# A change to a kernel

A Trainium2 kernel in raw Bass. Each change is traced through the code before it is run; then its result is given, and at the end why.

## The inputs

From the reference program:

~~~python
kernel_name = 'mk_xattn_ffn_d2_seqx_r8_36dc61'
~~~

The reference program's inputs, by name, type and shape:

~~~text
x: float32 [4, 256, 256]
ctx_512: float32 [4, 256, 64]
L0_xattn_Wq: float32 [64, 64]
L0_xattn_Wk: float32 [64, 64]
L0_xattn_gamma_raw: float32 []
L0_ffn_norm1_w: float32 [256]
L0_ffn_norm2_w: float32 [256]
L0_ffn_wq: float32 [256, 2048]
L0_ffn_wk: float32 [256, 512]
L0_ffn_wv: float32 [256, 512]
L0_ffn_wo: float32 [2048, 256]
L0_ffn_gate_w: float32 [256, 8]
L0_ffn_w1: float32 [8, 256, 512]
L0_ffn_w3: float32 [8, 256, 512]
L0_ffn_w2: float32 [8, 512, 256]
L1_ffn_ln1_w: float32 [256]
L1_ffn_wq: float32 [256, 2048]
L1_ffn_wk: float32 [256, 512]
L1_ffn_wv: float32 [256, 512]
L1_ffn_wo: float32 [2048, 256]
L1_ffn_ln2_w: float32 [256]
L1_ffn_gate_w: float32 [256, 8]
L1_ffn_w1: float32 [8, 256, 1024]
L1_ffn_w2: float32 [8, 1024, 256]
L1_ffn_w3: float32 [8, 256, 1024]
~~~

## The kernel

This version passes the check below. Parts that the changes do not touch are left out, as marked.

~~~python
from contextlib import ExitStack
import numpy as np
import concourse.bass as bass
from concourse import mybir
F32 = mybir.dt.float32
I32 = mybir.dt.int32
U32 = mybir.dt.uint32
BF16 = mybir.dt.bfloat16
F32R = mybir.dt.float32r
ALU = mybir.AluOpType
ACT = mybir.ActivationFunctionType
AX_X = mybir.AxisListType.X
P = 128
NB, S, D = 4, 256, 256
CD = 64
NT = NB * S // P
KB = D // P
TS = S // P
EPS = 1e-5
TOPK_SIM = int(S * 0.3)
ROUNDS = -(-TOPK_SIM // 8)
GH, GD = 4, 16
XKV, XG, XD = 8, 4, 8
XV = XD + 1
XR = 64
# ... lines 26 to 32 stand in the diff
XW = D + 1
NXS = (NE + 1) * NB * S // P
QW, KW = 2048, 512
OB = QW // P
WK0, WV0, WO0 = KB * QW, KB * (QW + KW), KB * (QW + 2 * KW)
WA = WO0 + OB * D
PIECE = KB * 2 * KW
PIECES = (WK0, 0, PIECE, WO0, WO0 + PIECE)
class Layer:
    def __init__(self, n, heads, kv, f, rope, act, a_at, m_at, x_at, k0, k_at, v_at):
        self.n, self.heads, self.kv, self.rope, self.act = n, heads, kv, rope, act
        self.first = {"A": (-1,), "M": (-1,), "X": (-1,), "K": k0, "V": (0, 1)}
        self.later = {"A": (a_at,), "M": (m_at,), "X": (x_at,), "K": k_at, "V": v_at}
        self.hd = QW // heads
        self.units = heads // 2
        self.kunits = kv // 2
        self.scale = float(1.0 / np.sqrt(self.hd))
        self.chunks = f // CF
        self.steps = self.chunks * NSLOT
    def due(self, job, c, n=0):
        return self.first[job][n] if c == 0 else (c - 1) * self.units + self.later[job][n]
# ... lines 54 to 61 stand in the diff
    c[:, C_ID:C_ID + P] = np.eye(P)
    c[:, C_TRI:C_TRI + P] = np.triu(np.ones((P, P)), 1)
    c[:, C_ONE:C_ONE + P] = 1.0
    c[:, C_MASK + P:C_MASK + 2 * P] = np.triu(np.full((P, P), NEG), 1)
    half = P // 2
    freq = (np.float32(1.0) / np.float32(1000000.0) ** (np.arange(0, P, 2, dtype=np.float32) / np.float32(P)))
    ang = (np.arange(S, dtype=np.float32)[:, None] * freq.astype(np.float32)[None, :]).astype(np.float32).T
    c[:, C_COS:C_COS + S] = np.concatenate([np.cos(ang)] * 2)
    c[:half, C_SIN:C_SIN + S] = np.sin(ang)
    c[half:, C_SIN:C_SIN + S] = -np.sin(ang)
    part = np.zeros(XR, np.int64)
    part[:len(PARTS_K) * XD] = np.repeat(PARTS_K, XD)
# ... lines 74 to 85 stand in the diff
        sp.dma_start(g["wraw"][:, at:at + PIECE], g["wa_in"][layer][:, at:at + PIECE]).then_inc(g["wa_loaded"][p], 16)
def tile_stats(nc, g, source, tile):
    at = slice(tile, tile + 1) if isinstance(tile, int) else bass.ds(tile, 1)
    return nc.vector.bn_stats(g["stat"][:, at, :].rearrange("p o s -> p (o s)"),
                              g[source][:, at, :].rearrange("p o d -> p (o d)"))
class Norm:
    def __init__(self, nc, g, sem, tag, source, mode, weight=None, banks=()):
# ... lines 93 to 98 left out
        self.first = NT + {"ln": 1, "rms": 3, "ln+rms": 4}[mode]
        self.scaled = self.first + {"ln": 1, "rms": 0, "ln+rms": 3}[mode]
        self.end = self.scaled + NT
        if mode == "ln+rms":
            self.kept = sem(f"{tag}_kept")
    def rows(self, tile):
        return self.scaled + tile + 1
    def pool(self, pool):
        qd, con, nc = self.g["qd"], self.g["con"], self.nc
        n = 2 if self.mode == "ln+rms" else 1
        pool.wait_ge(self.steps, self.first)
        nc.gpsimd.tensor_tensor(qd[:, 2:2 + n, :], qd[:, 0:n, :],
                                con[:, C_HALF:C_HALF + n * NT].rearrange("p (n t) -> p n t", n=n),
                                ALU.pow).then_inc(self.powed, 1)
    def vector(self, dve):
        nc, g, mode, steps = self.nc, self.g, self.mode, self.steps
        mv, qd, xn, src = (g[k] for k in ("mv", "qd", "xn", self.source))
# ... lines 116 to 119 left out
        if mode == "rms":
            nc.vector.tensor_tensor(qd[:, 6, :], mean, mean, ALU.mult).then_inc(steps, 1)
            dve.wait_ge(steps, n + 1)
            nc.vector.tensor_tensor(qd[:, 7, :], qd[:, 6, :], var, ALU.add).then_inc(steps, 1)
            dve.wait_ge(steps, n + 2)
            nc.vector.tensor_scalar(qd[:, 0, :], qd[:, 7, :], EPS, None, ALU.add).then_inc(steps, 1)
        else:
            nc.vector.tensor_scalar(qd[:, 0, :], var, EPS, None, ALU.add).then_inc(steps, 1)
        if mode == "ln+rms":
# ... lines 129 to 133 left out
            nc.vector.tensor_scalar(qd[:, 1, :], qd[:, 7, :], EPS, None, ALU.add).then_inc(steps, 1)
# ... lines 135 to 151 left out
        for t in range(NT):
            if shift is None:
                nc.vector.tensor_scalar(xn[:, t, :], src[:, t, :], qd[:, scale, t:t + 1], None, ALU.mult).then_inc(steps, 1)
            else:
                nc.vector.tensor_scalar(xn[:, t, :], src[:, t, :], qd[:, scale, t:t + 1], qd[:, shift, t:t + 1],
                                        ALU.mult, ALU.add).then_inc(steps, 1)
    def tensor(self, pe):
        for q in range(NT // 4):
            pe.wait_ge(self.steps, self.rows(4 * q + 3))
            for k in range(KB):
                for j in range(4):
                    mm = self.nc.tensor.transpose(self.g["bank"][self.banks[q * KB + k]][:, j * P:(j + 1) * P],
                                                  self.g["xn"][:, 4 * q + j, k * P:(k + 1) * P],
                                                  self.g["con"][:, C_ID:C_ID + P])
                mm.then_inc(self.turned, 1)
# ... lines 167 to 174 left out
    def keep(self, act, free, value):
        if self.mode == "ln+rms":
            qd = self.g["qd"]
            act.wait_ge(self.steps, self.end)
# ... lines 179 to 225 left out
    at = slice(PIECES[p], PIECES[p] + PIECE)
# ... lines 227 to 229 left out
    at = slice(PIECES[p], PIECES[p] + PIECE)
    engine.tensor_tensor(g["wlo"][:, at], g["wraw"][:, at], high_weights(g, PIECES[p], PIECE).bitcast(F32), ALU.subtract).then_inc(g["w_lo"][p], 1)
def front_phase(nc, g, sem, scratch, lay):
    x, y, con, sm, bank, mv, wgt = (g[k] for k in ("x", "y", "con", "sm", "bank", "mv", "wgt"))
# ... lines 234 to 241 left out
    ring = Ring(lay)
# ... lines 243 to 258 left out
    if lay.n == 0:
# ... lines 260 to 269 left out
        loaded = sem("g_loaded")
# ... lines 271 to 289 left out
    junk = scratch(f"{tag}_junk", [P, D])
# ... lines 291 to 293 left out
    logit = scratch(f"{tag}_logit", [P, NT, NE])
    best = scratch(f"{tag}_best", [P, NT, 8])
    arg = scratch(f"{tag}_arg", [P, NT, 8], U32)
    argf = scratch(f"{tag}_argf", [P, NT, 2])
    hot = [scratch(f"{tag}_hot{k}", [P, NT, NE]) for k in range(2)]
    both = scratch(f"{tag}_both", [P, NT, NE])
    held = scratch(f"{tag}_held", [P, NT + 1, NE])
    pos = scratch(f"{tag}_pos", [P, TS, NE])
    mine = scratch(f"{tag}_mine", [P, 2 * TS, NE])
# ... lines 303 to 317 stand in the diff
    sent_rows = sem(f"{tag}_sent_rows")
    ids_in = sem(f"{tag}_ids_in")
    y_turned = sem(f"{tag}_y_turned")
    pick2 = sem(f"{tag}_pick2")
    slot_ok = sem(f"{tag}_slot_ok")
    sent = g["sent"][lay.n]
    count_mm = sem(f"{tag}_count_mm")
# ... lines 325 to 331 left out
    rows = sem(f"{tag}_rows")
# ... lines 333 to 359 left out
    with nc.Block() as block:
        @block.sync
        def _(sp):
            if lay.n == 0:
                sp.dma_start(wqk, g["wqk_in"]).then_inc(loaded, 16)
                sp.dma_start(ctx_t, g["ctx_t_in"]).then_inc(loaded, 16)
                sp.dma_start(sm[:], g["small_in"]).then_inc(x_in, 16)
                sp.dma_start(x[:], g["x_in"]).then_inc(x_in, 16)
                sp.dma_start(con[:], g["const_in"]).then_inc(con_in, 16)
                load_pieces(sp, g, 0)
                sp.wait_ge(zeroed, 2)
                for n in range(2):
                    sp.dma_start(g["xs_dram"][n].rearrange("(t p) d -> p t d", p=P),
                                 zero.rearrange("p (o d) -> p o d", o=1).to_broadcast([P, NXS, XW])).then_inc(g["filled"][n], 16)
            sp.wait_ge(q_full[ring.bank("Q", G - 1)], ring.uses("Q", G - 1) + 1)
            sp.dma_start(g["ring"][:, 0:CHUNK_W], g["wm_in"][lay.n][0]).then_inc(g["ring_loaded"][lay.n], 16)
# ... lines 376 to 378 left out
        def _(pe):
# ... lines 380 to 383 left out
            def turn_output(b):
                ps = enter("Y", b)
                pe.wait_ge(w_rd, b + 1)
                for k in range(KB):
                    for t in range(TS):
                        mm = nc.tensor.transpose(ps[:, k * S + t * P:k * S + (t + 1) * P], y[:, b * TS + t, k * P:(k + 1) * P], ident)
                mm.then_inc(q_full[ring.bank("Y", b)], 1)
            def logits(b):
# ... lines 392 to 394 left out
                for t in range(TS):
                    for k in range(KB):
                        w = W_G + (lay.n * KB + k) * NE
                        mm = nc.tensor.matmul(ps[:, t * NE:(t + 1) * NE], yTr[:, k, t * P:(t + 1) * P], sm[:, w:w + NE],
                                              start=(k == 0), stop=(k == KB - 1))
                mm.then_inc(q_full[ring.bank("L", b)], 1)
            def ranks(b):
# ... lines 402 to 408 left out
                if b == NB - 1:
                    nc.tensor.matmul(psS[0][:, 0:NE], ones, held[:, NT, :], start=True, stop=True).then_inc(count_mm, 1)
            def similarities():
                pe.wait_ge(loaded, 32)
                for h in range(2):
                    nc.tensor.matmul(psQ[h][:], wqk, ctx_t[:, h * 2 * S:(h + 1) * 2 * S], start=True, stop=True).then_inc(qk_mm, 1)
                for b in range(NB):
                    pe.wait_ge(qk_sb, 2 * (b // 2 + 1))
                    for t in range(TS):
                        mm = nc.tensor.matmul(bank[1 + b][:, t * S:(t + 1) * S], qk[:, 0, b * S + t * P:b * S + (t + 1) * P],
                                              qk[:, 1, b * S:(b + 1) * S], start=True, stop=True)
                    mm.then_inc(sim_mm, 1)
                pe.wait_ge(con_in, 16)
            def turn_graph(b):
                ps = enter("A", b)
                pe.wait_ge(pick, PICKS * (b + 1))
                for t in range(TS):
                    for k in range(TS):
                        mm = nc.tensor.transpose(ps[:, k * S + t * P:k * S + (t + 1) * P],
                                                 left[b % 2][:, t * S + k * P:t * S + (k + 1) * P], ident)
                mm.then_inc(q_full[ring.bank("A", b)], 1)
            def turn_rows(b):
                ps = enter("X", b)
                pe.wait_ge(rows, TS * (b + 1))
                for k in range(KB):
                    for t in range(TS):
                        mm = nc.tensor.transpose(ps[:, k * S + t * P:k * S + (t + 1) * P], xr[:, t, k * P:(k + 1) * P], ident)
                mm.then_inc(q_full[ring.bank("X", b)], 1)
            def project(job, b, columns, first):
# ... lines 438 to 444 left out
                for i in range(columns // P):
                    for k in range(KB):
                        at = (WK0 + k * KW if job[0] == "K" else k * QW) + first + i * P
                        for wp, xp in TERMS:
                            mm = nc.tensor.matmul(ps[:, i * S:(i + 1) * S], weights(wp, at, P), yb[b % 2][xp][:, k, :],
                                                  start=(k == 0 and wp + xp == 0), stop=(k == KB - 1 and wp == 1))
                mm.then_inc(q_full[ring.bank(*job)], 1)
# ... lines 452 to 455 left out
            def value_rows(b, t):
                ps = enter("V", b, t)
                for k in range(KB):
                    for wp, xp in TERMS:
                        mm = nc.tensor.matmul(ps[:], yb[b % 2][xp][:, k, t * P:(t + 1) * P],
                                              weights(wp, WV0 + k * KW, KW),
                                              start=(k == 0 and wp + xp == 0), stop=(k == KB - 1 and wp == 1))
                mm.then_inc(q_full[ring.bank("V", b, t)], 1)
            def scores(u):
# ... lines 465 to 467 left out
                for i in range(2):
# ... lines 469 to 472 left out
                    for r, (c0, n, _) in enumerate(PARTS):
# ... lines 474 to 478 left out
                        mm = nc.tensor.matmul(psS[i][:, c0:c0 + n], lhs, rhs, start=True, stop=True)
                    mm.then_inc(s_mm, 1)
            def turn(u):
                pe.wait_ge(p_ok, 2 * (u + 1))
                for i in range(2):
                    if u >= 1:
                        pe.wait_ge(t_sb, 2 * u - 1 + i)
                    for j in range(3):
                        mm = nc.tensor.transpose(psT[i][:, j * P:(j + 1) * P], pr[u % 3][:, i, j * P:(j + 1) * P], ident)
                    mm.then_inc(t_mm, 1)
            def values(u):
# ... lines 490 to 503 left out
                for i in range(2):
# ... lines 505 to 507 left out
                    mm = nc.tensor.matmul(o[:, P:2 * P], v[b % 2][:, 1, kv * hd:(kv + 1) * hd], prT[u % 2][:, i, 2 * P:3 * P],
                                          start=False, stop=True)
                mm.then_inc(o_mm, 1)
            def output(u):
# ... lines 512 to 518 left out
                for t in range(TS):
                    for i in range(HB):
                        c = at * HB + i
                        for wp, xp in TERMS:
                            mm = nc.tensor.matmul(psW[:, t * D:(t + 1) * D], oT[u % 3][xp][:, i * S + t * P:i * S + (t + 1) * P],
# ... lines 524 to 526 left out
                mm.then_inc(out_mm, 1)
# ... lines 528 to 702 left out
        def _(pool):
# ... lines 704 to 747 left out
            def send(b):
                if b >= 1:
                    pool.wait_ge(sent, b * 2 * TS * 16)
                for k in range(2):
                    first = C_TOK + k * NT + b * TS
# ... lines 753 to 759 left out
                for k in range(2):
                    for t in range(TS):
                        i = k * TS + t
                        nc.gpsimd.indirect_dma_start(
                            g["xs_dram"][lay.n], bass.IndirectOffsetOnAxis(ap=slot[:, b, i:i + 1], axis=0),
                            xd[k][:, t, :], None).then_inc(sent, 16)
            if lay.n == 0:
                pool.wait_ge(con_in, 16)
                nc.gpsimd.memset(zero[:, 0:D], 0.0).then_inc(zeroed, 1)
                nc.gpsimd.tensor_copy(zero[:, D:XW], con[:, C_DUM:C_DUM + 1]).then_inc(zeroed, 1)
                pool.wait_ge(stats, 2 * NT + 1)
                nc.gpsimd.tensor_tensor(gq[:, 1, :], gq[:, 0, :], con[:, C_HALF:C_HALF + NT], ALU.pow).then_inc(rstd, 1)
# ... lines 772 to 774 left out
            nc.gpsimd.tensor_tensor(coef[:, 10:12, :], coef[:, 0:5:4, :],
                                    con[:, C_HALF:C_HALF + 2 * TS].rearrange("p (n t) -> p n t", n=2), ALU.pow).then_inc(chain, 1)
# ... lines 777 to 799 left out
        def _(dve):
            cos = con[:, C_COS:C_COS + S].rearrange("p (o s) -> p o s", o=1)
            sin = con[:, C_SIN:C_SIN + S].rearrange("p (o s) -> p o s", o=1)
            def row_stats():
# ... lines 804 to 810 left out
                nc.vector.tensor_scalar(gq[:, 0, :], gmv[:, :, 1], EPS, None, ALU.add).then_inc(stats, 1)
            def row_scales():
                dve.wait_ge(gate, 1)
                nc.vector.tensor_scalar(gam[:, 1:2], gam[:, 0:1], -1.0, 1.0, ALU.mult, ALU.add).then_inc(stats, 1)
# ... lines 815 to 821 left out
                nc.vector.tensor_scalar(gq[:, 4, :], gq[:, 2, :], 1.0, None, ALU.add).then_inc(stats, 1)
# ... lines 823 to 848 left out
            def mix(b):
# ... lines 850 to 853 left out
                nc.vector.scalar_tensor_tensor(out=xg, in0=psQ[j][:], scalar=gam[:, 2:3], in1=xg,
                                               op0=ALU.mult, op1=ALU.add).then_inc(q_free[j], 1)
                dve.wait_ge(q_free[j], ring.uses("A", b) + 1)
                nc.vector.scalar_tensor_tensor(out=xb, in0=left[b % 2], scalar=gam[:, 2:3], in1=xg,
                                               op0=ALU.mult, op1=ALU.add).then_inc(mixed, 1)
# ... lines 859 to 875 left out
            def first_coefficients():
# ... lines 877 to 879 left out
                nc.vector.tensor_scalar(c[0], var, EPS, None, ALU.add).then_inc(chain, 1)
# ... lines 881 to 885 left out
                nc.vector.tensor_scalar(c[4], c[3], EPS, None, ALU.add).then_inc(chain, 1)
# ... lines 887 to 903 left out
            def take(*job):
# ... lines 905 to 910 left out
                if lay.rope:
# ... lines 912 to 915 left out
                    nc.vector.tensor_tensor(dest(job), ps, cos.to_broadcast([P, 2, S]), ALU.mult).then_inc(taken, 1)
                    nc.vector.tensor_tensor(rot[m % 2][0:h], ps[h:P], sin[h:P].to_broadcast([h, 2, S]), ALU.mult).then_inc(taken, 1)
# ... lines 918 to 948 left out
            def add_output(b):
# ... lines 950 to 952 left out
                nc.vector.tensor_tensor(yt, yt, psW[:], ALU.add).then_inc(w_rd, 1)
            def top_two(b):
                j, n, at = ring.bank("L", b), PICK2 * b, slice(b * TS, (b + 1) * TS)
                dve.wait_ge(q_full[j], ring.uses("L", b) + 1)
                nc.vector.tensor_copy(logit[:, at, :].rearrange("p t e -> p (t e)"), psQ[j][:, 0:TS * NE]).then_inc(q_free[j], 1)
# ... lines 958 to 967 left out
                iota = con[:, C_IOTA:C_IOTA + NE].rearrange("p (o e) -> p o e", o=1).to_broadcast([P, TS, NE])
                for k in range(2):
                    nc.vector.tensor_tensor(hot[k][:, at, :], iota, argf[:, at, k:k + 1].to_broadcast([P, TS, NE]),
                                            ALU.is_equal).then_inc(pick2, 1)
                dve.wait_ge(pick2, n + 7)
                nc.vector.tensor_tensor(both[:, at, :], hot[0][:, at, :], hot[1][:, at, :], ALU.add).then_inc(pick2, 1)
                if b == 0:
                    dve.wait_ge(cleared, 1)
                for i in range(TS):
                    t = b * TS + i
                    dve.wait_ge(pick2, n + 8 + i)
                    nc.vector.tensor_tensor(held[:, t + 1, :], held[:, t, :], both[:, t, :], ALU.add).then_inc(pick2, 1)
            def places(b):
                j, at = ring.bank("R", b), slice(b * TS, (b + 1) * TS)
                dve.wait_ge(q_full[j], ring.uses("R", b) + 1)
                base = con[:, C_EROW:C_EROW + NE].rearrange("p (o e) -> p o e", o=1).to_broadcast([P, TS, NE])
                nc.vector.tensor_tensor(pos, psQ[j][:, 0:TS * NE].rearrange("p (t e) -> p t e", t=TS), base, ALU.add).then_inc(q_free[j], 1)
# ... lines 985 to 988 left out
                nc.vector.tensor_reduce(slotf, mine, AX_X, ALU.add).then_inc(placed, 1)
                dve.wait_ge(placed, 3 * (b + 1))
                nc.vector.tensor_copy(slot[:, b, :], slotf).then_inc(slot_ok, 1)
            def slots():
                n = 0
                def then(ins):
                    nonlocal n
# ... lines 996 to 1017 stand in the diff
                then(nc.vector.tensor_tensor(gap[:, 0, :], best[:, :, 1], best[:, :, 0], ALU.subtract))
                then(nc.vector.tensor_tensor(gap[:, 1, :], gap[:, 0, :], r3, ALU.mult))
                dve.wait_ge(exp_ok, 1)
                then(nc.vector.tensor_scalar(gap[:, 2, :], wgt[:, 2, :], 1.0, None, ALU.add))
                then(nc.vector.reciprocal(wgt[:, 0, :], gap[:, 2, :]))
                then(nc.vector.tensor_tensor(wgt[:, 1, :], wgt[:, 2, :], wgt[:, 0, :], ALU.mult))
# ... lines 1024 to 1077 left out
def key_rows(nc, g, sem, scratch):
    con = g["con"]
    rep = [scratch(f"k_rep{i}", [P, XKV * S]) for i in range(2)]
    part = [scratch(f"k_part{i}", [P, XKV * S // 2]).bitcast(BF16) for i in range(2)]
    loaded = [sem(f"k_loaded{i}") for i in range(2)]
# ... lines 1083 to 1085 left out
    def fetch(sp, b):
        if b >= 2:
            sp.wait_ge(left, 2 * (b - 1))
        sp.dma_start(rep[b % 2], g["ctx_rep_in"][b]).then_inc(loaded[b % 2], 16)
# ... lines 1090 to 1093 left out
    def scalar(act, n):
        b = n // 2
        act.wait_ge(loaded[b % 2], 16 * (b // 2 + 1))
# ... lines 1097 to 1101 left out
    def vector(dve, n):
# ... lines 1103 to 1105 left out
        nc.vector.scalar_tensor_tensor(out=part[b % 2] if n % 2 else rep[b % 2], in0=part[b % 2], scalar=mask, in1=rep[b % 2],
                                       op0=ALU.mult, op1=ALU.add).then_inc(left, 1)
    return fetch, store, scalar, vector
def expert_phase(nc, g, sem, scratch, lay):
    con, sm, bank, ring, acc, x, y, wgt = (g[k] for k in ("con", "sm", "bank", "ring", "rows", "x", "y", "wgt"))
    tag, NS, C = f"e{lay.n}", lay.steps, lay.chunks
    ident = con[:, C_ID:C_ID + P]
    up = [scratch(f"{tag}_up{i}", [P, CF]) for i in range(2)]
    hid = [scratch(f"{tag}_hid{i}", [P, CF]) for i in range(2)]
    hidT = [scratch(f"{tag}_hidT{i}", [P, CF // P, P]) for i in range(2)]
    xsT = scratch(f"{tag}_xsT", [P, NSLOT, KB, P])
    home = scratch(f"{tag}_home", [P, NSLOT], U32)
    spare = scratch(f"{tag}_spare", [P, NSLOT])
    FB = CF // P
# ... lines 1120 to 1132 left out
    stored = sem(f"{tag}_stored")
    loaded, row_in, got = g["ring_loaded"][lay.n], g["row_in"], g["got"]
    psH, psT, psD, psX = bank[0:2], bank[2:4], bank[4:6], bank[6:8]
    planes = [g["ring"][:, k * NT * D:(k + 1) * NT * D].rearrange("p (t d) -> p t d", t=NT) for k in range(2)]
    if lay.n == 0:
        fetch_keys, store_keys, round_keys, split_keys = key_rows(nc, g, sem, scratch)
    KEYS_AT = [12 + 4 * n for n in range(2 * NB)]
# ... lines 1140 to 1150 stand in the diff
            for c in range(1, C):
                if c >= 2:
                    sp.wait_ge(dn_mm, (c - 1) * NSLOT)
                sp.dma_start(ring[:, c % 2 * CHUNK_W:(c % 2 + 1) * CHUNK_W], g["wm_in"][lay.n][c]).then_inc(loaded, 16)
                if lay.n == 0 and c == 1:
                    for b in range(NB):
                        store_keys(sp, b)
                        if b + 2 < NB:
                            fetch_keys(sp, b + 2)
            sp.wait_ge(back, 16 * NSLOT)
            for q in range(NT // 2):
                for k in range(2):
                    sp.dma_start(planes[k][:, 2 * q:2 * q + 2, :],
                                 g["ys_dram"][lay.n][k * NB * S + 2 * q * P:k * NB * S + 2 * (q + 1) * P, :].rearrange("(t p) d -> p t d", p=P)
                                 ).then_inc(got[k][q], 16)
            if lay.n == 1:
                for q in range(NT // 2):
                    sp.wait_ge(mixed, 4 * (q + 1))
                    sp.dma_start(g["out"][:, 2 * q:2 * q + 2, :], x[:, 2 * q:2 * q + 2, :]).then_inc(stored, 16)
# ... lines 1170 to 1175 stand in the diff
            pool.wait_ge(home_ok, 2)
            for t in range(NSLOT):
                pool.wait_ge(added, (C - 1) * NSLOT + t + 1)
                nc.gpsimd.indirect_dma_start(g["ys_dram"][lay.n], bass.IndirectOffsetOnAxis(ap=home[:, t:t + 1], axis=0),
                                             acc[:, t, 0:D], None).then_inc(back, 16)
        @block.tensor
        def _(pe):
            at = {}
            def turn_rows(t):
                pe.wait_ge(row_in[t], 16 * (lay.n + 1))
                if t >= 2:
                    pe.wait_ge(in_xs, KB * (t - 1))
                for k in range(KB):
                    mm = nc.tensor.transpose(psX[t % 2][:, k * P:(k + 1) * P], acc[:, t, k * P:(k + 1) * P], ident)
# ... lines 1190 to 1196 stand in the diff
                    pe.wait_ge(in_xs, KB * (t + 1))
# ... lines 1198 to 1206 stand in the diff
                if s >= 2:
                    pe.wait_ge(hidt_sb, s - 1)
                for k in range(FB):
                    mm = nc.tensor.transpose(psT[s % 2][:, k * P:(k + 1) * P], hid[s % 2][:, k * P:(k + 1) * P], ident)
                mm.then_inc(hidt_mm, 1)
            def down(s):
                c = s // NSLOT
                pe.wait_ge(hidt_sb, s + 1)
# ... lines 1215 to 1223 stand in the diff
            for s in range(NS + 2):
                if s < NS:
                    hidden(s)
                if s + 2 < NSLOT:
                    turn_rows(s + 2)
                if 1 <= s < NS + 1:
# ... lines 1230 to 1233 left out
        def _(act):
            def take_rows(t):
                act.wait_ge(turned, t + 1)
                for k in range(KB):
                    w = W_N + (2 * lay.n + 1) * KB + k
                    nc.scalar.activation(xsT[:, t, k, :], psX[t % 2][:, k * P:(k + 1) * P], ACT.Copy,
                                         scale=sm[:, w:w + 1]).then_inc(in_xs, 1)
            def activate(s):
# ... lines 1242 to 1244 left out
                nc.scalar.activation(up[s % 2], psH[s % 2][:, 0:CF], lay.act).then_inc(up_sb, 1)
            def take(s):
# ... lines 1247 to 1249 left out
                nc.scalar.activation(hidT[s % 2].rearrange("p k t -> p (k t)"), psT[s % 2][:, 0:CF], ACT.Copy).then_inc(hidt_sb, 1)
            take_rows(0)
            take_rows(1)
            for s in range(NS + 1):
                if s < NS:
                    activate(s)
                if s + 2 < NSLOT:
# ... lines 1257 to 1262 left out
        def _(dve):
            def hide(s):
# ... lines 1265 to 1267 left out
                nc.vector.tensor_tensor(hid[s % 2], up[s % 2], psH[s % 2][:, CF:2 * CF], ALU.mult).then_inc(hid_ok, 1)
            def gather(s):
                c, t = divmod(s, NSLOT)
                dve.wait_ge(dn_mm, s + 1)
                if c == 0:
                    nc.vector.tensor_copy(acc[:, t, 0:D], psD[s % 2][:, 0:D]).then_inc(added, 1)
                    return
                dve.wait_ge(added, s - NSLOT + 1)
                nc.vector.tensor_tensor(acc[:, t, 0:D], acc[:, t, 0:D], psD[s % 2][:, 0:D], ALU.add).then_inc(added, 1)
            for s in range(NS + 2):
                if s < NS:
                    hide(s)
                if s == NSLOT:
# ... lines 1281 to 1290 stand in the diff
                if lay.n == 0 and s in KEYS_AT:
                    split_keys(dve, KEYS_AT.index(s))
            dve.wait_ge(summed, NT // 2)
            for q in range(NT // 2):
                for k in range(2):
                    dve.wait_ge(got[k][q], 16 * (lay.n + 1))
                    for t in (2 * q, 2 * q + 1):
                        if k:
                            dve.wait_ge(mixed, 4 * q + 1 + t % 2)
                        nc.vector.scalar_tensor_tensor(out=x[:, t, :], in0=planes[k][:, t, :], scalar=wgt[:, k, t:t + 1],
                                                       in1=x[:, t, :], op0=ALU.mult, op1=ALU.add).then_inc(mixed, 1)
# ... lines 1302 to 1305 left out
def cross_phase(nc, g, sem, scratch):
    con, bank, x, xn, keys = (g[k] for k in ("con", "bank", "x", "xn", "keys_dram"))
# ... lines 1308 to 1311 left out
    high = scratch("x_high", [P, NT * D // 2]).bitcast(BF16).rearrange("p (t d) -> p t d", t=NT)
    mid = scratch("x_mid", [P, NT * D // 2]).bitcast(BF16).rearrange("p (t d) -> p t d", t=NT)
# ... lines 1314 to 1316 left out
    add = [scratch(f"x_add{i}", [P, 8 * TS, XD]) for i in range(2)]
# ... lines 1318 to 1324 left out
    loaded = sem("x_loaded")
# ... lines 1326 to 1362 left out
    with nc.Block() as block:
        @block.sync
        def _(sp):
            sp.dma_start(tok, g["ctx_tok_in"]).then_inc(loaded, 16)
# ... lines 1367 to 1383 left out
        def _(pool):
# ... lines 1385 to 1390 left out
            def step(b, j):
                at = unit(b, j, 0)
                if at:
                    n, u, _ = at
                    rows = xslot[:, u // 2].rearrange("p t (h g c) -> p t h g c", h=2, g=XG)[:, :, u % 2]
# ... lines 1396 to 1409 left out
        def _(dve):
            nc.vector.tensor_copy(ident, con[:, C_ID:C_ID + P]).then_inc(vals_ok, 1)
            norm.vector(dve)
            def split_queries(b):
                tiles = slice(b * TS, (b + 1) * TS)
                xb = xn[:, tiles, :]
                dve.wait_ge(norm.steps, norm.rows(b * TS + TS - 1))
                nc.vector.tensor_copy(high[:, tiles], xb).then_inc(split, 1)
                dve.wait_ge(split, 4 * b + 1)
                nc.vector.tensor_tensor(xb, xb, high[:, tiles], ALU.subtract).then_inc(split, 1)
                dve.wait_ge(split, 4 * b + 2)
                nc.vector.tensor_copy(mid[:, tiles], xb).then_inc(split, 1)
# ... lines 1422 to 1427 left out
            dve.wait_ge(loaded, 16)
            dve.wait_ge(blank, 3)
            def step(b, j):
                at = unit(b, j, 0)
                if at:
# ... lines 1433 to 1443 left out
                    if u % 2 == 0:
# ... lines 1445 to 1447 left out
                        tiles = slice(c * TS, (c + 1) * TS) if isinstance(c, int) else bass.ds(c * TS, TS)
# ... lines 1449 to 1452 left out
                if at and at[1] % 2 == 0:
# ... lines 1454 to 1463 left out
                    for t in range(TS):
                        tile = slice(c * TS + t, c * TS + t + 1) if isinstance(c, int) else bass.ds(c * TS + t, 1)
                        xt = x[:, tile, 8 * XD * w:8 * XD * (w + 1)].rearrange("p o (k h c) -> p (o h) k c", k=2, h=2)
                        nc.vector.tensor_tensor(xt, xt, add[w % 2][:, 8 * t:8 * t + 8].rearrange("p (h k e) d -> p h k (e d)", h=2, k=2),
                                                ALU.add).then_inc(fin, 1)
# ... lines 1469 to 1474 left out
        def _(act):
            def spread_queries(b):
                tiles = slice(b * TS, (b + 1) * TS)
                for i, (part, lo, hi) in enumerate([(high, 0, 3), (mid, 3, 5)]):
                    act.wait_ge(split, 4 * b + 1 + 2 * i)
                    src = part[:, tiles].rearrange("p t (h o c) -> p (t h) o c", o=1, c=XD)
                    nc.scalar.activation(xq[:, tiles, :, lo * XD:hi * XD].rearrange("p t h (r c) -> p (t h) r c", c=XD),
                                         src.to_broadcast([P, TS * XKV * XG, hi - lo, XD]), ACT.Copy).then_inc(spread, 1)
            spread_queries(0)
            def step(b, j):
# ... lines 1485 to 1495 left out
                for q in range(4):
                    if at:
# ... lines 1498 to 1501 left out
                        nc.scalar.activation(pT[u % 4][:, q // 2, q % 2], psP[q % 2][:], ACT.Exp,
                                             scale=float(1.0 / np.sqrt(np.float32(XD)))).then_inc(expd, 1)
# ... lines 1504 to 1513 left out
        def _(pe):
            def step(b, j):
# ... lines 1516 to 1519 left out
                for at, base in ((plain, 0), (shifted, 2 * S)):
# ... lines 1521 to 1527 left out
                    for h in range(2):
                        for t in range(TS):
                            mm = nc.tensor.transpose(psT[:, base + h * S + t * P:base + h * S + (t + 1) * P],
                                                     xslot[:, u // 2, t, u % 2 * W2 + h * P:u % 2 * W2 + (h + 1) * P], ident)
                if plain or shifted:
                    mm.then_inc(t_mm, 1)
                seen, lessmax, back = unit(b, j, 0), unit(b, j, 3), unit(b, j, 8)
                for q in range(4):
                    t, e = divmod(q, 2)
                    half = slice(64 * e, 64 * e + 64)
                    if seen:
# ... lines 1539 to 1543 left out
                        for h in range(2):
                            mm = nc.tensor.matmul(psS[e][:, h * S:(h + 1) * S],
                                                  qt[1 - par][half, h * S + t * P:h * S + (t + 1) * P],
                                                  kslot[half, u, :], start=True, stop=True)
                        mm.then_inc(s_mm, 1)
# ... lines 1549 to 1558 left out
                if back and back[1] % 2 == 0:
# ... lines 1560 to 1564 left out
                    for t in range(TS):
                        for h in range(2):
                            mm = nc.tensor.transpose(psU[:, (2 * t + h) * P:(2 * t + h + 1) * P],
                                                     osb[w % 2][:, h * S + t * P:h * S + (t + 1) * P], con[:, C_ID:C_ID + P])
                    mm.then_inc(u_mm, 1)
            def output(b, j):
                for m, lag in ((0, 6), (1, 7)):
                    at = unit(b, j, lag)
                    if at and at[1] % 2 == 0:
# ... lines 1574 to 1580 left out
                        for i in range(4):
                            mm = nc.tensor.matmul(psO[32 * i:32 * i + 32, :], vals[:, w, m, i // 2, :],
                                                  pT[(2 * w + i // 2) % 4][:, m, i % 2], start=(m == 0), stop=(m == TS - 1))
                        mm.then_inc(o_mm, 1)
            pe.wait_ge(vals_ok, 1)
            sweep(pe, step)
def program(nc, x_in, ctx_t, ctx_tok, ctx_rep, wqk, small, const, wa0, wa1, wm0, wm1, out):
    ctx = ExitStack()
    with ctx:
        def sb(name, shape, dt=F32):
            return ctx.enter_context(nc.sbuf_tensor(name, shape, dt))
        def sem(name):
            return ctx.enter_context(nc.semaphore(name))
        g = {
            "bank": [ctx.enter_context(nc.psum_tensor(f"bank{i}", [P, 512], F32)) for i in range(8)],
            "x": sb("x", [P, NT, D]),
            "y": sb("y", [P, NT, D]),
            "con": sb("con", [P, C_END]),
            "sm": sb("sm", [P, W_END]),
            "stat": sb("stat", [P, NT, 6]),
# ... lines 1601 to 1608 stand in the diff
            "ys_dram": [nc.dram_tensor(f"ys{n}", ((2 * NT + NSLOT) * P, D), F32, kind="Internal").ap() for n in range(2)],
            "filled": [sem(f"filled{n}") for n in range(2)],
            "sent": [sem(f"sent{n}") for n in range(2)],
            "row_in": [sem(f"row_in{t}") for t in range(NSLOT)],
            "keys_dram": nc.dram_tensor("keys", (NB, P, XKV, S), BF16, kind="Internal").ap(),
            "wa_loaded": [sem(f"wa_loaded{p}") for p in range(len(PIECES))],
            "w_hi": sem("w_hi"),
# ... lines 1616 to 1619 left out
        def phase(f, *args, give_back=False):
            with ExitStack() as own:
# ... lines 1622 to 1625 left out
                f(nc, g, own_sem if give_back else sem,
                  lambda name, shape, dt=F32: own.enter_context(nc.sbuf_tensor(name, shape, dt))[:], *args)
# ... lines 1628 to 1634 left out
        RING, ROWS = 2 * CHUNK_W * 4, NSLOT * XW * 4
        HI_O = 4 * (WO0 + WA)
        def at(name, shape, offset, dt=F32):
# ... lines 1638 to 1643 left out
        for n, lay in enumerate(LAYERS):
# ... lines 1645 to 1660 left out
def kernel(**inputs):
    import concourse.bacc as _bacc
    from concourse.bass_utils import run_bass_kernel_spmd as _run
    def tiles(a):
# ... lines 1665 to 1701 left out
~~~

## The check

Each version is built for the chip and then run in the instruction-level simulator with its race detector on. The run must end, and the outputs must be finite and agree with the reference within bounds. A version can fail by a data race, a semaphore race, a deadlock, NaN or inf, wrong values, a read of memory that it has not written, or a refusal by the build. The simulator fills memory that was never written with NaN and refuses most reads of bytes that still belong to an earlier tile. The race detector takes semaphore waits and drains, with what follows from them, as order. Queue order serves between TensorE's matmuls and transposes, except in the row-tile case below; on another engine it does not order a compute instruction's write after an earlier compute instruction's read, whatever the distance. It also counts as data races, when nothing orders them, two engines on one PSUM bank and 32-partition quadrant, reads included; two matmuls from different row tiles of one tiling mode into one bank and quadrant; and two Pool instructions in which different Q7 cores both read or both write the same 16 partitions, the cores being counted from each operand's start partition. A wait on an engine's compute instruction covers its earlier compute instructions. Most reads of SBUF or PSUM bytes last written under another tensor's name are refused, padding included.

## Change 1, to the kernel above

~~~diff
--- before.py
+++ after.py
@@ -26,7 +26,10 @@
 PARTS_K = (0, 1, 2, 0, 1, 0)
 NE = 8
 CF = 256
-NSLOT = (2 * NB * S + NE * (P - 1)) // P
+SUB = 128
+NQ = P // SUB
+NSLOT = -(-((2 * NB * S + NE * (SUB - 1)) // SUB) // NQ)
+FILLS = NB * S // SUB
 EW = KB * 2 * CF + CF // P * D
 CHUNK_W = NE * EW
 NEG = -1.0e30
@@ -54,8 +57,8 @@
 LAYERS = [Layer(0, 16, 4, 512, True, ACT.Silu, 3, 3, 5, (-1, 2), (6, 9), (7, 8)),
           Layer(1, 32, 8, 1024, False, ACT.Relu, None, 3, 5, (-1, 2, 3, 4), (7, 8, 9, 10), (11, 12))]
 C_ID, C_TRI, C_ONE, C_MASK, C_COS, C_SIN = 0, 128, 256, 384, 640, 896
-C_GM, C_IOTA, C_THR, C_TILE, C_HALF, C_M1, C_M2, C_EROW, C_TOK, C_DUM, C_END = (
-    1152, 1156, 1164, 1172, 1196, 1212, 1213, 1214, 1222, 1238, 1239)
+C_GM, C_IOTA, C_THR, C_TILE, C_HALF, C_M1, C_M2, C_EROW, C_TOK, C_DUM, C_ROW, C_END = (
+    1152, 1156, 1164, 1196, 1220, 1236, 1237, 1238, 1246, 1270, 1271, 1272)
 W_N, W_G, W_GAM, W_END = 0, 8, 40, 41
 def constants():
     c = np.zeros((P, C_END), np.float32)
@@ -74,12 +77,13 @@
     c[:, C_M1] = np.tile(np.where(part >= 1, -1.0, 0.0), P // XR)
     c[:, C_M2] = np.tile(np.where(part == 2, -1.0, 0.0), P // XR)
     c[:, C_IOTA:C_IOTA + NE] = np.arange(NE)
-    c[:, C_THR:C_THR + NT] = P * np.arange(NT)
-    c[:, C_TILE:C_TILE + 24] = np.arange(24)
+    c[:, C_THR:C_THR + FILLS] = SUB * np.arange(FILLS)
+    c[:, C_TILE:C_TILE + NSLOT] = NQ * np.arange(NSLOT) + np.arange(P)[:, None] // SUB
     c[:, C_HALF:C_HALF + 2 * NT] = -0.5
     c[:, C_EROW:C_EROW + NE] = NB * S * np.arange(NE)
-    c[:, C_TOK:C_TOK + 2 * NT] = P * np.arange(2 * NT) + np.arange(P)[:, None]
-    c[:, C_DUM] = 2 * NB * S + np.arange(P)
+    c[:, C_TOK:C_TOK + 24] = P * np.arange(24) + np.arange(P)[:, None]
+    c[:, C_DUM] = 2 * NB * S
+    c[:, C_ROW] = np.arange(P) % SUB
     return c
 def load_pieces(sp, g, layer):
     for p, at in enumerate(PIECES):
@@ -303,15 +307,15 @@
     slot = scratch(f"{tag}_slot", [P, NB, 2 * TS], U32)
     slotf = scratch(f"{tag}_slotf", [P, 2 * TS])
     count = scratch(f"{tag}_count", [P, NE])
-    fills = scratch(f"{tag}_fills", [1, NE, NT])
-    tiles = scratch(f"{tag}_tiles", [1, NE])
-    end = scratch(f"{tag}_end", [1, NE])
-    passed = scratch(f"{tag}_passed", [1, NSLOT, NE])
-    skipped = scratch(f"{tag}_skipped", [1, NSLOT, NE])
-    expert = scratch(f"{tag}_expert", [1, NSLOT])
-    begun = scratch(f"{tag}_begun", [1, NSLOT])
-    tile_row = scratch(f"{tag}_tile_row", [1, NSLOT])
-    capped = scratch(f"{tag}_capped", [1, NSLOT])
+    fills = scratch(f"{tag}_fills", [P, NE, FILLS])
+    tiles = scratch(f"{tag}_tiles", [P, NE])
+    end = scratch(f"{tag}_end", [P, NE])
+    passed = scratch(f"{tag}_passed", [P, NSLOT, NE])
+    skipped = scratch(f"{tag}_skipped", [P, NSLOT, NE])
+    expert = scratch(f"{tag}_expert", [P, NSLOT])
+    begun = scratch(f"{tag}_begun", [P, NSLOT])
+    tile_row = scratch(f"{tag}_tile_row", [P, NSLOT])
+    capped = scratch(f"{tag}_capped", [P, NSLOT])
     gap = scratch(f"{tag}_gap", [P, 3, NT])
     squared = sem(f"{tag}_squared")
     rms = sem(f"{tag}_rms")
@@ -996,22 +1000,22 @@
                     n += 1
                     ins.then_inc(tail, 1)
                     dve.wait_ge(tail, n)
-                thr = con[0:1, C_THR:C_THR + NT].rearrange("p (o k) -> p o k", o=1).to_broadcast([1, NE, NT])
-                iota = con[0:1, C_TILE:C_TILE + NSLOT]
+                thr = con[:, C_THR:C_THR + FILLS].rearrange("p (o k) -> p o k", o=1).to_broadcast([P, NE, FILLS])
+                iota = con[:, C_TILE:C_TILE + NSLOT]
                 dve.wait_ge(count_mm, 1)
                 then(nc.vector.tensor_copy(count, psS[0][:, 0:NE]))
-                then(nc.vector.tensor_tensor(fills, count[0:1].rearrange("p (e o) -> p e o", o=1).to_broadcast([1, NE, NT]), thr, ALU.is_gt))
+                then(nc.vector.tensor_tensor(fills, count.rearrange("p (e o) -> p e o", o=1).to_broadcast([P, NE, FILLS]), thr, ALU.is_gt))
                 then(nc.vector.tensor_reduce(tiles, fills, AX_X, ALU.add))
-                then(nc.vector.tensor_tensor_scan(end, con[0:1, C_ONE:C_ONE + NE], tiles, 0.0, ALU.mult, ALU.add))
-                then(nc.vector.tensor_tensor(passed, end.rearrange("p (o e) -> p o e", o=1).to_broadcast([1, NSLOT, NE]),
-                                             iota.rearrange("p (t o) -> p t o", o=1).to_broadcast([1, NSLOT, NE]), ALU.is_le))
-                then(nc.vector.tensor_tensor(skipped, passed, tiles.rearrange("p (o e) -> p o e", o=1).to_broadcast([1, NSLOT, NE]),
+                then(nc.vector.tensor_tensor_scan(end, con[:, C_ONE:C_ONE + NE], tiles, 0.0, ALU.mult, ALU.add))
+                then(nc.vector.tensor_tensor(passed, end.rearrange("p (o e) -> p o e", o=1).to_broadcast([P, NSLOT, NE]),
+                                             iota.rearrange("p (t o) -> p t o", o=1).to_broadcast([P, NSLOT, NE]), ALU.is_le))
+                then(nc.vector.tensor_tensor(skipped, passed, tiles.rearrange("p (o e) -> p o e", o=1).to_broadcast([P, NSLOT, NE]),
                                              ALU.mult))
                 then(nc.vector.tensor_reduce(expert, passed, AX_X, ALU.add))
                 then(nc.vector.tensor_reduce(begun, skipped, AX_X, ALU.add))
                 then(nc.vector.tensor_tensor(begun, iota, begun, ALU.subtract))
-                then(nc.vector.scalar_tensor_tensor(out=tile_row, in0=expert, scalar=float(NB * S // P), in1=begun, op0=ALU.mult, op1=ALU.add))
-                nc.vector.tensor_scalar(g["src"], tile_row, float(P), None, ALU.mult)
+                then(nc.vector.scalar_tensor_tensor(out=tile_row, in0=expert, scalar=float(FILLS), in1=begun, op0=ALU.mult, op1=ALU.add))
+                nc.vector.tensor_scalar(g["src"], tile_row, float(SUB), con[:, C_ROW:C_ROW + 1], ALU.mult, ALU.add)
                 then(nc.vector.tensor_scalar(capped, expert, float(NE - 1), None, ALU.min))
                 then(nc.vector.tensor_scalar(g["offs"], capped, float(EW), None, ALU.mult))
                 dve.wait_ge(rms, 2 * NB)
@@ -1140,11 +1144,6 @@
     with nc.Block() as block:
         @block.sync
         def _(sp):
-            first = [sp.value_load(g["src"][0:1, t:t + 1], min_val=0, max_val=(NXS - 1) * P) for t in range(2)]
-            sp.wait_ge(g["sent"][lay.n], NB * 2 * TS * 16)
-            for t in range(NSLOT):
-                r = first[t] if t < 2 else sp.value_load(g["src"][0:1, t:t + 1], min_val=0, max_val=(NXS - 1) * P)
-                sp.dma_start(acc[:, t, :], g["xs_dram"][lay.n][bass.ds(r, P), :]).then_inc(row_in[t], 16)
             if lay.n == 0:
                 fetch_keys(sp, 0)
                 fetch_keys(sp, 1)
@@ -1170,6 +1169,10 @@
                 sp.wait_ge(stored, 16 * (NT // 2))
         @block.gpsimd
         def _(pool):
+            pool.wait_ge(g["sent"][lay.n], NB * 2 * TS * 16)
+            for t in range(NSLOT):
+                nc.gpsimd.indirect_dma_start(acc[:, t, :], None, g["xs_dram"][lay.n],
+                                             bass.IndirectOffsetOnAxis(ap=g["src"][:, t:t + 1], axis=0)).then_inc(row_in[t], 16)
             for q in range(NT // 2):
                 both = slice(2 * q, 2 * q + 2)
                 nc.gpsimd.tensor_tensor(x[:, both, :], x[:, both, :], y[:, both, :], ALU.add).then_inc(summed, 1)
@@ -1190,7 +1193,8 @@
                 mm.then_inc(turned, 1)
             def hidden(s):
                 c, t = divmod(s, NSLOT)
-                at[s] = nc.tensor.value_load(g["offs"][0:1, t:t + 1], min_val=0, max_val=(NE - 1) * EW)
+                at[s] = [nc.tensor.value_load(g["offs"][j * SUB:j * SUB + 1, t:t + 1], min_val=0, max_val=(NE - 1) * EW)
+                         for j in range(NQ)]
                 if t == 0:
                     pe.wait_ge(loaded, (c + 1) * 16)
                 if c == 0:
@@ -1198,9 +1202,10 @@
                 if s >= 2:
                     pe.wait_ge(hid_ok, s - 1)
                 for k in range(KB):
-                    w = at[s] + (c % 2 * CHUNK_W + k * 2 * CF)
-                    mm = nc.tensor.matmul(psH[s % 2][:], xsT[:, t, k, :], ring[:, bass.ds(w, 2 * CF)],
-                                          start=(k == 0), stop=(k == KB - 1))
+                    for j in range(NQ):
+                        w, rows = at[s][j] + (c % 2 * CHUNK_W + k * 2 * CF), slice(j * SUB, (j + 1) * SUB)
+                        mm = nc.tensor.matmul(psH[s % 2][rows, :], xsT[:, t, k, rows], ring[:, bass.ds(w, 2 * CF)],
+                                              start=(k == 0), stop=(k == KB - 1))
                 mm.then_inc(up_mm, 1)
             def turn(s):
                 pe.wait_ge(hid_ok, s + 1)
@@ -1215,9 +1220,10 @@
                 if s >= 2:
                     pe.wait_ge(added, s - 1)
                 for k in range(FB):
-                    w = at[s] + (c % 2 * CHUNK_W + KB * 2 * CF + k * D)
-                    mm = nc.tensor.matmul(psD[s % 2][:, 0:D], hidT[s % 2][:, k, :], ring[:, bass.ds(w, D)],
-                                          start=(k == 0), stop=(k == FB - 1))
+                    for j in range(NQ):
+                        w, rows = at[s][j] + (c % 2 * CHUNK_W + KB * 2 * CF + k * D), slice(j * SUB, (j + 1) * SUB)
+                        mm = nc.tensor.matmul(psD[s % 2][rows, 0:D], hidT[s % 2][:, k, rows], ring[:, bass.ds(w, D)],
+                                              start=(k == 0), stop=(k == FB - 1))
                 mm.then_inc(dn_mm, 1)
             turn_rows(0)
             turn_rows(1)
@@ -1281,10 +1287,10 @@
                     for t in range(NSLOT):
                         dve.wait_ge(row_in[t], 16 * (lay.n + 1))
                     ids = acc[:, :, D:XW].rearrange("p t o -> p (t o)")
-                    nc.vector.scalar_tensor_tensor(out=spare, in0=ids, scalar=float(2 * NB * S), in1=con[:, C_TILE:C_TILE + NSLOT],
+                    nc.vector.scalar_tensor_tensor(out=spare, in0=ids, scalar=float(2 * NB * S), in1=con[:, C_TOK:C_TOK + NSLOT],
                                                    op0=ALU.is_ge, op1=ALU.mult).then_inc(home_ok, 1)
                     dve.wait_ge(home_ok, 1)
-                    nc.vector.scalar_tensor_tensor(out=home, in0=spare, scalar=float(P), in1=ids,
+                    nc.vector.scalar_tensor_tensor(out=home, in0=spare, scalar=1.0, in1=ids,
                                                    op0=ALU.mult, op1=ALU.add).then_inc(home_ok, 1)
                 if s >= 2:
                     gather(s - 2)
@@ -1601,8 +1607,8 @@
             "mv": sb("mv", [P, NT, 2]),
             "qd": sb("qd", [P, 8, NT]),
             "wgt": sb("wgt", [P, 3, NT]),
-            "offs": sb("offs", [1, NSLOT], I32)[:],
-            "src": sb("src", [1, NSLOT], I32)[:],
+            "offs": sb("offs", [P, NSLOT], I32)[:],
+            "src": sb("src", [P, NSLOT], U32)[:],
             "x_in": x_in, "ctx_t_in": ctx_t, "ctx_tok_in": ctx_tok, "ctx_rep_in": ctx_rep, "wqk_in": wqk,
             "small_in": small, "const_in": const, "wa_in": [wa0, wa1], "wm_in": [wm0, wm1], "out": out,
             "xs_dram": [nc.dram_tensor(f"xs{n}", (NXS * P, XW), F32, kind="Internal").ap() for n in range(2)],
~~~

### Trace

1. The diff in order, facts only.
- Header: adds `SUB`, `NQ`, `FILLS` and rewrites `NSLOT`.
- Constants: `C_TILE` to `C_END` move, `C_ROW` is added, and the `C_TOK` and `C_DUM` contents change.
- Front scratch: nine tensors go from one partition to 128.
- `slots()`: the same chain on all partitions, and `g["src"]` gains a per-row term.
- Expert sync: value loads, the `sent` wait and 23 row loads go.
- Expert Pool: the same wait and 23 gathers come in, incrementing `row_in[t]`.
- PE: `hidden` and `down` loop over `NQ`.
- DVE: `spare` uses `C_TOK`, and the factor in `home` becomes 1.0.
- `offs` and `src` become `[P, NSLOT]`, with `src` now U32.

2. Numbers. `NQ = 128 // 128 = 1`. (2048 + 8*127) // 128 = 3064 // 128 = 23, and the negated division by 1 leaves `NSLOT = 23`, as before. `FILLS = 1024 // 128 = 8`, equal to `NT`. Every shape built on them is unchanged in its free size.

3. Columns of `con`. THR 1164 holds 8 of 32 columns. TILE 1196 holds 23 of 24. HALF 1220 to 1236 holds 16. M1 is 1236 and M2 is 1237. EROW is 1238 to 1246, TOK 1246 to 1270 (24), DUM 1270, ROW 1271 and END 1272. Nothing overlaps. `con` grows by 33 words, 132 bytes per partition. The one-partition scratches already reserved their bytes on all partitions, so that growth is nil. `src` and `offs` likewise add nothing.

4. Does the routing chain have data on partitions 1 to 127? `count` is copied from `psS[0][:, 0:NE]`, the product with `ones`, so each partition holds the totals. `thr`, `iota` and `C_ONE` are filled for all rows. `np.arange(P)[:, None] // SUB` is 0 everywhere, so every partition computes what partition 0 did. `then` waits on each link, which is needed because the Trainium skill's VectorE page says a same-engine read after a write is not safe by queue order. The `src` write has no increment of its own, but the `capped` instruction after it does, and a wait on that covers it.

5. Values of `src`: `tile_row * 128 + C_ROW`, one immediate and one fp32 `[P, 1]` pointer, a legal pair. Slot 0 with expert 0 gives rows 0 to 127. For an unused slot the expert is 8. At least 16 tiles are filled, so `begun` is at most 22 - 16 = 6, the tile is 70, and the last row is 9087. `xs_dram` has 72 * 128 = 9216 rows. All values are exact in fp32 and non-negative for U32.

6. Dummy rows. `zero[:, D:XW]` now carries 2048 in each row instead of 2048 + p. `spare` is (id >= 2048) * (128t + p), and `home` is spare + id. For t = 0, p = 5 this gives 2053. For t = 22, p = 127 it gives 2048 + 2943 = 4991, and `ys_dram` has 39 * 128 = 4992 rows. The old formula gave 128t + 2048 + p, the same. Real ids are below 2048 and pass unchanged, because the first 16 TOK columns are as before. Scatter targets stay unique.

7. Gather operands: destination `acc[:, t, :]`, no output offset, source `xs_dram`, offsets `src[:, t:t+1]` on axis 0, issued by Pool. Indirect DMA belongs to Pool, and the form mirrors the existing scatter with the offset on the input side. `src` is written in the front block and read in the next one. All 257 words of each row are written.

8. Counts. There are 4 * 2 * 2 = 16 sends at 16 each, 256 in all, and `NB * 2 * TS * 16` is 256. Each `row_in[t]` receives 16 per layer, and both readers wait for `16 * (lay.n + 1)`, 16 then 32. PE `turn_rows(0)` and DVE at s = 23 therefore wait as before. Each gather has its own semaphore within a layer, so partial counts do not mix.

9. Could Pool's new wait close a cycle? The sends were issued in the earlier block and need nothing from this one. The `summed` adds follow the gathers, and DVE waits for `summed` only after its main loop. The later Pool wait `home_ok >= 2` needs `row_in`, whose gathers are already issued. No cycle forms.

10. The matmuls. With j = 0, `rows` is 0:128, `psH[s % 2][0:128, :]` is the whole bank as before, and the start and stop flags are the same. `value_load` reads `offs[0:1]`, now in a list of one. PE registers do not grow.

11. What did the removed sync block hold back? `sp.wait_ge(g["sent"][lay.n], ...)` stood before `fetch_keys(sp, 0)` and the load of chunk 1. The scatters read front scratch `xd` and `slot`, and of the sends `send(b)` itself waits only for earlier ones; what the block's end does about the last four is not in the printed lines. `fetch_keys(0)` and `(1)` write `rep[0]` and `rep[1]`, new scratch in freed space, with no printed wait on `sent` now. Do those bytes coincide? Expert scratch before `rep` is about 6144 + 23552 + 184 = 29880 bytes, so `rep` spans about 29880 to 46264 above its base. The declaration of `xd`, some allocations before `slot`, the code after the last `send`, and the placement lines 1628 to 1634 and 1638 to 1643 are left out. The overlap cannot be formed from printed lines, so this stays an open risk of a data race.

12. Chunk 1 goes to the second half of `ring`. No printed line makes an in-flight scatter read it. In layer 1 there is no key fetch, so only this load moved ahead of `sent`. The other expert scratch (`xsT`, `home`, `up`) is written only after `row_in`, hence after Pool's wait.

13. `acc` in layer 1: sync waits for `back` at 16 * 23 within layer 0's block, so the scatters out of `acc` have landed before the next gathers. The DRAM fill is overwritten by sends as before, and the gathers come after `sent`. The `filled` wait is in left-out lines that the diff does not touch.

14. Weighing. With `SUB = 128` the arithmetic reproduces the old rows, weights and homes, and bounds and counts hold. The riskiest new access is the early `rep` fetch against the last sends' reads of `xd` and `slot`, which could be a data race if the addresses meet and the block's end does not wait for those sends. For the gathers themselves, `pool.wait_ge(g["sent"][lay.n], NB * 2 * TS * 16)` closes the order. No certain fault is found, so a pass is the forecast, with a race as the main alternative.

Verdict before the run: it passes the check (chance of passing: 66 in 100).

### Result

The version failed with a semaphore race.

~~~text
SemaphoreRace: PE (I-4759) waits for semaphore $146 ring_loaded0 >= 16, which can be met by SP (I-75) (incremented it to 16) and also by SP (I-4546) (incremented it to 32): on hardware the wait may pass after either.
~~~

## Trying a fix

PE's wait for `ring_loaded0 >= 16` is the one in `hidden(0)`. I-75 is the chunk 0 load that SP issues in the front block, and I-4546 is the chunk 1 load in the expert block. SP never waits for the first before it issues the second, as `dn_mm` guards only `c >= 2`; being issued in sequence does not order their increments. The change took away the `sent` wait and the 23 row loads between them, on which the old order likely rested. A repair must put chunk 1's increment after chunk 0's, so SP waits for `loaded` before each later load. For `c >= 2` the `dn_mm` wait already comes after PE's wait for chunk c - 1. The same deletion left `fetch_keys` free of `sent`, step 11's risk, so that wait returns too.

~~~diff
--- before.py
+++ after.py
@@ -1145,8 +1145,10 @@
         @block.sync
         def _(sp):
+            sp.wait_ge(g["sent"][lay.n], NB * 2 * TS * 16)
             if lay.n == 0:
                 fetch_keys(sp, 0)
                 fetch_keys(sp, 1)
             for c in range(1, C):
+                sp.wait_ge(loaded, c * 16)
                 if c >= 2:
                     sp.wait_ge(dn_mm, (c - 1) * NSLOT)
~~~

With `c * 16` SP sees 16 before chunk 1 is issued, so the increment to 32 follows the one that PE counts, in both layers. All awaited loads are already issued, and `sent` reaches 256 from the front block, so no deadlock forms. No semaphore count or space changes. What remains is a fault that the first one hid, perhaps in the gathers by Pool or in some left-out order that the row loads on SP supplied. Chance of passing: 80 in 100.

The patched version passed the check.

The wait on `loaded` cures the race that was reported, and no further fault was found; the patched version was not run on a chip. "A repair must put chunk 1's increment after chunk 0's" is too strong: after PE's wait would also do. The `sent` wait is not proven on its own. Pool's gathers stay. What the try says of `c >= 2` rests on the calls of `down` in left-out lines; the new wait on `loaded` covers those loads as well.

## Why change 1 failed

The rule that decides the case: an increment that a `>=` wait did not count is safe if it is ordered after that wait or after the increments that it counted; here chunk 1's was ordered after neither. The Trainium skill's DMA page advises one semaphore per in-flight slot, because the later load's engine completions can fill the count. Before the change the removed row loads likely protected the pair: SP issued them behind chunk 0's load, and PE waits for `row_in[0]` in `turn_rows(0)` before `hidden(0)`. On a chip PE could multiply by chunk 0 weights not yet landed.

The trace in hindsight. Step 12 stopped short. Its sentences "Chunk 1 goes to the second half of `ring`" and "only this load moved ahead of `sent`" are true, but it checked the destination bytes only against scatters in flight and never counted the `.then_inc(loaded, 16)` on that load. Step 11 listed the load behind the removed wait, then followed only `rep`. Step 8 counted `sent` and `row_in` but not `ring_loaded`. Step 14 then found "No certain fault", which the run refutes.

The suspicion could be formed from printed lines: two loads on one semaphore, a wait for 16, and no printed wait of SP on it at c = 1. The version before the change had all three as well and passed, so these lines alone do not settle the verdict.

The open risk of step 11, `rep` against the last sends, was not reported. The patched version waits for `sent` ahead of those fetches, so its pass does not show whether the bytes meet. The sums of steps 2, 3, 5 and 11 recount correctly.

To carry over. When a wait or other work is removed from a queue or moved off it, list every DMA behind it by the semaphore it increments as well as by its bytes. For each semaphore that successive DMAs increment, find what orders the later increment after the increments that a wait counts or after that wait, or what has already shown the waiter the counted ones, as `row_in[0]` likely did before the change.
